# Decoder block: state-space scan, quantised expert MLP, top-2 expert mixture, layer normalisation

A Trainium2 kernel in raw Bass, and a series of changes to it. Each change is traced through the code, then its result is given.

The kernel runs a decoder block over B = 4 batches of 256 tokens, held as TT = 2 tiles of 128 tokens. The sync, tensor, scalar, Pool and vector engines each run their own instruction stream, and counting semaphores are all that orders one engine after another. Each compute engine's `body(b, m)` interleaves the scan and quantised expert of batch b with the routed experts of batch m; the Pool's loop calls it with m = b - 1, after a first part that handles batch 0. The gate and up products rotate through the banks of `ps_gu`, the down products accumulate in `ps_out`, and `ps_a`, `ps_b` and `ps_tr` are reused in turn for transposes and small products. Many waits within one engine go through chain semaphores such as `pool_chain`, which the helper `then` increments and awaits.

## The inputs

The reference program's inputs, by name, type and shape:

~~~text
x: float32 [4, 256, 256]
fside_BxS2xS2_0: float32 [4, 256, 256]
ctx_1024: float32 [4, 256, 128]
L0_attn_Lambda_unconstrained_re: float32 [32]
L0_attn_Lambda_im: float32 [32]
L0_attn_B_re: float32 [32, 256]
L0_attn_B_im: float32 [32, 256]
L0_attn_C_re: float32 [256, 32]
L0_attn_C_im: float32 [256, 32]
L0_attn_D: float32 [256]
L0_attn_log_Delta: float32 [64]
L0_ffn_gate_up_proj: float32 [8, 352, 256]
L0_ffn_down_proj: float32 [8, 256, 176]
L0_ffn_router_w: float32 [8, 256]
~~~

## The kernel

This version passes the check below. Parts that the changes do not touch are left out, as marked.

~~~python
from contextlib import ExitStack
import math
import concourse.bass as bass
from concourse import mybir
F32 = mybir.dt.float32
F32R = mybir.dt.float32r
BF16 = mybir.dt.bfloat16
I32 = mybir.dt.int32
U32 = mybir.dt.uint32
ALU = mybir.AluOpType
ACT = mybir.ActivationFunctionType
AX = mybir.AxisListType
P = 128
B = 4
S = 256
D = 256
TT = S // P
DC = D // P
HALF = 32
G4 = 4
I2 = 128
E = 8
H = 176
GU = 2 * H
EH = E * H
HC = EH // P
GUW = E * GU + E
SLOTS = TT * E
BANKS = 4
GROUPS = [(0, 4), (4, 8), (8, HC)]
EXPERTS_OF_GROUP = [-(-hi * P // H) for _, hi in GROUPS]
LN_EPS = 1e-5
SSM_EPS = 1e-4
NEG_BIAS = 0.01
Q_EPS = 1e-6
QMAX = 127.0
ROUND = 1.5 * 2.0 ** 23
ROUND13 = 1.5 * 2.0 ** 10
EULER = math.e
TWO_PI = 6.2831850
assert EH % P == 0 and GU <= 512
def decoder_block(nc, x, xT, wT, dwT, bT, c1, c2, params, d_rows, guT, dpT, out):
    with ExitStack() as ctx:
        def sb(name, shape, dt=F32):
            return ctx.enter_context(nc.sbuf_tensor(name, shape, dt))
        def sem(name):
            return ctx.enter_context(nc.semaphore(name))
        ps_gu = ctx.enter_context(nc.psum_tensor("ps_gu", [P, BANKS, 512], F32))
        ps_a = ctx.enter_context(nc.psum_tensor("ps_a", [P, 512], F32))
        ps_b = ctx.enter_context(nc.psum_tensor("ps_b", [P, 512], F32))
        ps_tr = ctx.enter_context(nc.psum_tensor("ps_tr", [P, 512], F32))
        ps_out = ctx.enter_context(nc.psum_tensor("ps_out", [P, 512], F32))
        u_tok = sb("u_tok", [P, TT, D])
        u_feat = sb("u_feat", [P, DC, S])
        w_feat = sb("w_feat", [P, DC, 2 * I2])
        dw_feat = sb("dw_feat", [P, D])
        bt = sb("bt", [P, DC, P])
        c1_raw, c2_raw = sb("c1_raw", [P, D]), sb("c2_raw", [P, D])
        cw1, cw2 = sb("cw1", [P, D]), sb("cw2", [P, D])
        d_raw, d_plus1 = sb("d_raw", [P, D]), sb("d_plus1", [P, D])
        par = sb("par", [P, 3])
        gu_raw = sb("gu_raw", [P, DC, GUW])
        gu_hi, gu_lo = sb("gu_hi", [P, DC, GUW], F32R), sb("gu_lo", [P, DC, GUW], F32R)
        dp_raw = sb("dp_raw", [P, HC, D])
        dp_hi, dp_lo = sb("dp_hi", [P, HC, D], F32R), sb("dp_lo", [P, HC, D], F32R)
        ident, ones = sb("ident", [P, P]), sb("ones", [P, P])
        times = sb("times", [P, S])
        expert_no = sb("expert_no", [P, E])
        minus_half, ln_eps = sb("minus_half", [P, TT]), sb("ln_eps", [P, TT])
        half_pair = sb("half_pair", [P, 2, DC])
        signs = sb("signs", [P, 3])
        euler = sb("euler", [P, 1])
        round_bias, unround_bias = sb("round_bias", [P, 1]), sb("unround_bias", [P, 1])
        sv = sb("sv", [P, 32])
        cyc = sb("cyc", [P, 6, S])
        cos_t, sin_t = sb("cos_t", [P, S]), sb("sin_t", [P, S])
        table_t, table = sb("table_t", [P, S]), sb("table", [P, S])
        v_in, z = sb("v_in", [P, S]), sb("z", [P, S])
        zc, zs = sb("zc", [P, S]), sb("zs", [P, S])
        u_res = sb("u_res", [P, TT, D])
        s1, x1 = sb("s1", [P, TT, D]), sb("x1", [P, TT, D])
        st1, mv1, rs1 = sb("st1", [P, TT, 6]), sb("mv1", [P, TT, 2]), sb("rs1", [P, 2, TT])
        amax_w, rec_w = sb("amax_w", [P, DC + 1]), sb("rec_w", [P, DC + 1])
        amax_x, ratio = sb("amax_x", [P, DC]), sb("ratio", [P, DC])
        smooth = sb("smooth", [P, 2, DC])
        xs, ws = sb("xs", [P, DC, S]), sb("ws", [P, DC, 2 * I2])
        qmax, qsc, qinv = sb("qmax", [P, 4]), sb("qsc", [P, 4]), sb("qinv", [P, 4])
        xq_r, wq_r = sb("xq_r", [P, TT, D]), sb("wq_r", [P, 2, D])
        xq, wq = sb("xq", [P, DC, S], BF16), sb("wq", [P, DC, 2 * I2], BF16)
        diag = sb("diag", [P, 2, P])
        scale_rows = sb("scale_rows", [P, S])
        gate, up, sgate, act2 = (sb(n, [P, S]) for n in ("gate", "up", "sgate", "act2"))
        amax_a, ratio2 = sb("amax_a", [P, 1]), sb("ratio2", [P, 1])
        smooth2 = sb("smooth2", [P, 2])
        as2, dws2 = sb("as2", [P, S]), sb("dws2", [P, D])
        qmax2, qsc2, qinv2 = sb("qmax2", [P, 4]), sb("qsc2", [P, 4]), sb("qinv2", [P, 4])
        aq_r, dq_r = sb("aq_r", [P, TT, I2]), sb("dq_r", [P, DC, I2])
        aq, dq = sb("aq", [P, S], BF16), sb("dq", [P, D], BF16)
        diag2 = sb("diag2", [P, 2, P])
        scale_rows2 = sb("scale_rows2", [P, D])
        y2, s2, x2 = sb("y2", [P, TT, D]), sb("s2", [P, TT, D]), sb("x2", [P, TT, D])
        st2, mv2, rs2 = sb("st2", [P, TT, 6]), sb("mv2", [P, TT, 2]), sb("rs2", [P, 2, TT])
        x2_hi, x2_lo = sb("x2_hi", [P, DC, S], F32R), sb("x2_lo", [P, DC, S], F32R)
        x2_res = sb("x2_res", [P, TT, D])
        logits, top = sb("logits", [P, TT, E]), sb("top", [P, TT, 8])
        top_at, top_no = sb("top_at", [P, TT, 8], U32), sb("top_no", [P, TT, 2])
        gap, half_tanh = sb("gap", [P, TT]), sb("half_tanh", [P, TT])
        share = sb("share", [P, 2, TT])
        one_hot = sb("one_hot", [P, TT, E])
        combine = sb("combine", [P, TT, E])
        sil = sb("sil", [P, BANKS, H])
        hid = sb("hid", [P, EH])
        hid_hi, hid_lo = sb("hid_hi", [P, HC, P], F32R), sb("hid_lo", [P, HC, P], F32R)
        s3, y3 = sb("s3", [P, D]), sb("y3", [P, TT, D])
        st3, mv3, rs3 = sb("st3", [P, 6]), sb("mv3", [P, 2]), sb("rs3", [P, 2])
        l_par, l_bt, l_c, l_d, l_gu, l_dp = (sem(n) for n in ("l_par", "l_bt", "l_c", "l_d", "l_gu", "l_dp"))
        l_uf, l_ut, l_w, l_dw = (sem(n) for n in ("l_uf", "l_ut", "l_w", "l_dw"))
        consts_ready, cw_ready, weights_hi, weights_lo = (
            sem(n) for n in ("consts_ready", "cw_ready", "weights_hi", "weights_lo"))
        delta_ready, ln_ready, decay_log_ready, decay_ready, cycles_ready, trig_ready, table_ready = (
            sem(n) for n in ("delta_ready", "ln_ready", "decay_log_ready", "decay_ready", "cycles_ready",
                             "trig_ready", "table_ready"))
        dve_chain, act_chain, pool_chain = sem("dve_chain"), sem("act_chain"), sem("pool_chain")
        dve_ffn_chain = sem("dve_ffn_chain")
        (p_done, z_ready, zc_ready, zs_ready, y_done, ures_ready, var1_ready, rstd1_ready, x1_ready, x1T_done,
         w_max_done, ratio_ready, smooth_ready, xs_ready, ws_ready, xsT_done, wsT_done, qsc_ready, diag_ready,
         xqr_ready, wqr_ready, xqT_done, wqT_done, xq_ready, wq_ready, h_done, rows_done, rows_ready,
         gate_ready, sgate_ready, ratio2_ready, smooth2_ready, as2_ready, as2T_done, dws2T_done, qsc2_ready,
         diag2_ready, aqr_ready, dqr_ready, aqT_done, dqT_done, aq_ready, dq_ready, out2_done, rows2_done,
         rows2_ready, var2_ready, rstd2_ready, x2_ready, x2T_done, x2hi_ready, x2lo_ready, x2res_ready,
         logits_done, gap_ready, tanh_ready) = (sem(n) for n in (
             "p_done z_ready zc_ready zs_ready y_done ures_ready var1_ready rstd1_ready x1_ready x1T_done "
             "w_max_done ratio_ready smooth_ready xs_ready ws_ready xsT_done wsT_done qsc_ready diag_ready "
             "xqr_ready wqr_ready xqT_done wqT_done xq_ready wq_ready h_done rows_done rows_ready "
             "gate_ready sgate_ready ratio2_ready smooth2_ready as2_ready as2T_done dws2T_done qsc2_ready "
             "diag2_ready aqr_ready dqr_ready aqT_done dqT_done aq_ready dq_ready out2_done rows2_done "
             "rows2_ready var2_ready rstd2_ready x2_ready x2T_done x2hi_ready x2lo_ready x2res_ready "
             "logits_done gap_ready tanh_ready").split())
        gu_done, sil_ready, hid_ready = sem("gu_done"), sem("sil_ready"), sem("hid_ready")
        hidT_done, hid_hi_ready, hid_lo_ready = (
            sem(n) for n in ("hidT_done", "hid_hi_ready", "hid_lo_ready"))
        moe_done, moe_read, var3_ready, rstd3_ready, y3_ready = (
            sem(n) for n in ("moe_done", "moe_read", "var3_ready", "rstd3_ready", "y3_ready"))
        stored = [sem("stored0"), sem("stored1")]
        NG = len(GROUPS)
        def first(b):
            return isinstance(b, int) and b == 0
        block = ctx.enter_context(nc.Block())
        @block.sync
        def _(sp):
            def load(b):
                if not first(b):
                    sp.wait_ge(p_done, b)
                sp.dma_start(u_feat[:], xT[b].rearrange("(c p) s -> p c s", p=P)).then_inc(l_uf, 16)
                if first(b):
                    sp.dma_start(bt[:], bT.rearrange("(c p) m -> p c m", p=P)).then_inc(l_bt, 16)
                if not first(b):
                    sp.wait_ge(ures_ready, b)
# ... lines 159 to 169 left out
            def store(b, t):
                sp.wait_ge(y3_ready, b * TT + t + 1)
                sp.dma_start(out[b, t * P:(t + 1) * P], y3[:, t]).then_inc(stored[t], 16)
# ... lines 173 to 187 left out
        def _(pe):
            def split_matmul(dst, l_hi, l_lo, r_hi, r_lo, start, stop):
                pe.matmul(dst, l_hi, r_hi, start=start, stop=False)
                pe.matmul(dst, l_hi, r_lo, start=False, stop=False)
                return pe.matmul(dst, l_lo, r_hi, start=False, stop=stop)
            def gate_up(b, k):
                t, e = divmod(k, E)
                if k == 0:
                    pe.wait_ge(x2hi_ready, b + 1)
                    pe.wait_ge(x2lo_ready, b + 1)
                if k >= BANKS:
                    pe.wait_ge(hid_ready, b * SLOTS + k - BANKS + 1)
                for c in range(DC):
                    tok, col = slice(t * P, (t + 1) * P), slice(e * GU, (e + 1) * GU)
                    last = split_matmul(ps_gu[:, k % BANKS, 0:GU], x2_hi[:, c, tok], x2_lo[:, c, tok],
                                        gu_hi[:, c, col], gu_lo[:, c, col], c == 0, c == DC - 1)
                last.then_inc(gu_done, 1)
# ... lines 205 to 214 left out
            def down(b, t, g):
# ... lines 216 to 219 left out
                for c in range(lo, hi):
                    last = split_matmul(ps_out[:, 0:D], hid_hi[:, c], hid_lo[:, c], dp_hi[:, c], dp_lo[:, c],
                                        c == 0, c == HC - 1)
                if g == NG - 1:
                    last.then_inc(moe_done, 1)
            def transpose_to(dst, src, done):
                for i, block_ in enumerate(src):
                    last = pe.transpose(dst[:, i * P:(i + 1) * P], block_, ident[:])
                last.then_inc(done, 1)
            def blocks(a, rows, cols):
                return [a[:, r, c * P:(c + 1) * P] for c in range(cols) for r in range(rows)]
            def row_broadcast(dst, dg, done):
                for i in range(2):
                    last = pe.matmul(dst[:, i * P:(i + 1) * P], ones[:], dg[:, i], start=True, stop=True)
                last.then_inc(done, 1)
            def state_in(b):
# ... lines 236 to 249 left out
            def x1_transpose(b):
                pe.wait_ge(x1_ready, b + 1)
                transpose_to(ps_a, blocks(x1, TT, DC), x1T_done)
            def smooth_transpose(b):
                pe.wait_ge(xs_ready, b + 1)
                transpose_to(ps_b, blocks(xs, DC, TT), xsT_done)
                pe.wait_ge(ws_ready, b + 1)
                transpose_to(ps_a, blocks(ws, DC, 2), wsT_done)
            def quant_transpose(b):
                pe.wait_ge(xqr_ready, b + 1)
                transpose_to(ps_b, blocks(xq_r, TT, DC), xqT_done)
                pe.wait_ge(wqr_ready, b + 1)
                transpose_to(ps_a, blocks(wq_r, 2, DC), wqT_done)
            def expert_in(b):
# ... lines 264 to 269 left out
                last.then_inc(h_done, 1)
                pe.wait_ge(diag_ready, b + 1)
                row_broadcast(ps_a, diag, rows_done)
            def smooth2_transpose(b):
                pe.wait_ge(as2_ready, b + 1)
                transpose_to(ps_a, [as2[:, t * P:(t + 1) * P] for t in range(TT)], as2T_done)
                transpose_to(ps_b, [dws2[:, c * P:(c + 1) * P] for c in range(DC)], dws2T_done)
            def quant2_transpose(b):
                pe.wait_ge(aqr_ready, b + 1)
                transpose_to(ps_a, [aq_r[:, t] for t in range(TT)], aqT_done)
                pe.wait_ge(dqr_ready, b + 1)
                transpose_to(ps_b, [dq_r[:, c] for c in range(DC)], dqT_done)
            def expert_out(b):
# ... lines 283 to 287 left out
                last.then_inc(out2_done, 1)
                pe.wait_ge(diag2_ready, b + 1)
                row_broadcast(ps_b, diag2, rows2_done)
            def x2_transpose(b):
                pe.wait_ge(x2_ready, b + 1)
                transpose_to(ps_b, blocks(x2, TT, DC), x2T_done)
# ... lines 294 to 302 left out
            def body(b, m):
                for k in range(SLOTS):
                    if m is not None:
                        gate_up(m, k)
                        if k == 3:
                            hid_transpose(m, 0, 0)
                        if k == 6:
                            hid_transpose(m, 0, 1)
                        if k == 7:
                            down(m, 0, 0)
                        if k == 8:
                            hid_transpose(m, 0, 2)
                        if k == 9:
                            down(m, 0, 1)
                        if k == 11:
                            down(m, 0, 2)
                            hid_transpose(m, 1, 0)
                        if k == 14:
                            hid_transpose(m, 1, 1)
                    if b is not None:
                        if k == 0:
                            state_in(b)
                        if k == 2:
                            state_out(b)
                        if k == 4:
                            x1_transpose(b)
                        if k == 6:
                            smooth_transpose(b)
                        if k == 8:
                            quant_transpose(b)
                        if k == 9:
                            expert_in(b)
                        if k == 12:
                            smooth2_transpose(b)
                        if k == 13:
                            quant2_transpose(b)
                        if k == 14:
                            expert_out(b)
                if b is not None:
                    x2_transpose(b)
                if m is not None:
                    down(m, 1, 0)
                    hid_transpose(m, 1, 2)
                    down(m, 1, 1)
                if b is not None:
                    router(b)
                if m is not None:
                    down(m, 1, 2)
# ... lines 351 to 370 left out
        def _(act):
            steps = [0]
            def then(ins):
                steps[0] += 1
                ins.then_inc(act_chain, 1)
                act.wait_ge(act_chain, steps[0])
            def silu(b, k):
                act.wait_ge(gu_done, b * SLOTS + k + 1)
                act.activation(sil[:, k % BANKS], ps_gu[:, k % BANKS, 0:H], ACT.Silu).then_inc(sil_ready, 1)
            def hid_hi_copy(b, t, g):
                lo, hi = GROUPS[g]
                act.wait_ge(hidT_done, b * TT * NG + t * NG + g + 1)
                act.activation(hid_hi[:, lo:hi], ps_tr[:, 0:(hi - lo) * P].rearrange("p (c m) -> p c m", m=P),
                               ACT.Copy).then_inc(hid_hi_ready, 1)
            def smooth_x(b):
                act.wait_ge(smooth_ready, b + 1)
                for c in range(DC):
                    last = act.activation(xs[:, c], ps_a[:, c * S:(c + 1) * S], ACT.Copy,
                                          scale=smooth[:, 1, c:c + 1])
                last.then_inc(xs_ready, 1)
            def quant_x(b):
                act.wait_ge(qsc_ready, b + 1)
                for t in range(TT):
                    last = act.activation(xq_r[:, t], ps_b[:, t * D:(t + 1) * D], ACT.Identity,
                                          scale=qinv[:, t:t + 1], bias=round_bias[:])
                last.then_inc(xqr_ready, 1)
            def unround_x(b):
                act.wait_ge(xqT_done, b + 1)
                act.activation(xq[:], ps_b[:].rearrange("p (c s) -> p c s", c=DC), ACT.Identity,
                               bias=unround_bias[:]).then_inc(xq_ready, 1)
            def rows_copy(b):
                act.wait_ge(rows_done, b + 1)
                act.activation(scale_rows[:], ps_a[:, 0:S], ACT.Copy).then_inc(rows_ready, 1)
            def expert_silu(b):
                act.wait_ge(gate_ready, b + 1)
                act.activation(sgate[:], gate[:], ACT.Silu).then_inc(sgate_ready, 1)
            def quant_a(b):
                act.wait_ge(qsc2_ready, b + 1)
                for t in range(TT):
                    last = act.activation(aq_r[:, t], ps_a[:, t * I2:(t + 1) * I2], ACT.Identity,
                                          scale=qinv2[:, t:t + 1], bias=round_bias[:])
                last.then_inc(aqr_ready, 1)
            def unround_a(b):
                act.wait_ge(aqT_done, b + 1)
                act.activation(aq[:], ps_a[:, 0:S], ACT.Identity, bias=unround_bias[:]).then_inc(aq_ready, 1)
            def rows2_copy(b):
                act.wait_ge(rows2_done, b + 1)
                act.activation(scale_rows2[:], ps_b[:, 0:D], ACT.Copy).then_inc(rows2_ready, 1)
# ... lines 419 to 424 left out
            def gap_tanh(b):
                act.wait_ge(gap_ready, b + 1)
                act.activation(half_tanh[:], gap[:], ACT.Tanh, scale=0.5).then_inc(tanh_ready, 1)
            def body(b, m):
                for k in range(SLOTS):
                    if m is not None:
                        if k > 0:
                            silu(m, k - 1)
                        if k == 5:
                            hid_hi_copy(m, 0, 0)
                        if k == 8:
                            hid_hi_copy(m, 0, 1)
                        if k == 10:
                            hid_hi_copy(m, 0, 2)
                        if k == 13:
                            hid_hi_copy(m, 1, 0)
                    if b is not None:
                        if k == 6:
                            smooth_x(b)
                        if k == 8:
                            quant_x(b)
                        if k == 9:
                            unround_x(b)
                        if k == 10:
                            rows_copy(b)
                        if k == 11:
                            expert_silu(b)
                        if k == 13:
                            quant_a(b)
                        if k == 14:
                            unround_a(b)
                        if k == 15:
                            rows2_copy(b)
                if m is not None:
                    silu(m, SLOTS - 1)
                    hid_hi_copy(m, 1, 1)
                if b is not None:
                    x2_hi_copy(b)
                if m is not None:
                    hid_hi_copy(m, 1, 2)
                if b is not None:
                    gap_tanh(b)
# ... lines 467 to 491 left out
        def _(pool):
            steps = [0]
            def then(ins):
                steps[0] += 1
                ins.then_inc(pool_chain, 1)
                pool.wait_ge(pool_chain, steps[0])
            def restart():
                pool.sem_clear(pool_chain)
                steps[0] = 0
# ... lines 501 to 507 left out
            def zs_product(b):
                pool.wait_ge(z_ready, b + 1)
                pool.tensor_tensor(zs[:], z[:], sin_t[:], ALU.mult).then_inc(zs_ready, 1)
            def rstd(n, var_ready, mv, rs, ready):
                pool.wait_ge(var_ready, n)
                then(pool.tensor_tensor(rs[:, 0], mv[:, :, 1], ln_eps[:], ALU.add))
                pool.tensor_tensor(rs[:, 1], rs[:, 0], minus_half[:], ALU.pow).then_inc(ready, 1)
            def smoothing(b):
                pool.wait_ge(ratio_ready, b + 1)
                for i in range(2):
                    last = pool.tensor_tensor(smooth[:, i], ratio[:], half_pair[:, i], ALU.pow)
                last.then_inc(smooth_ready, 1)
            def smoothing2(b):
                pool.wait_ge(ratio2_ready, b + 1)
                for i in range(2):
                    last = pool.tensor_tensor(smooth2[:, i:i + 1], ratio2[:], half_pair[:, i, 0:1], ALU.pow)
                last.then_inc(smooth2_ready, 1)
            def diagonals(n, sc_ready, sc, dg, ready):
                pool.wait_ge(sc_ready, n)
                for i in range(2):
                    last = pool.tensor_tensor(dg[:, i], ident[:], sc[:, i:i + 1].broadcast_to([P, P]), ALU.mult)
                last.then_inc(ready, 1)
            def keep_x2(b):
                pool.wait_ge(x2_ready, b + 1)
                if not first(b):
                    pool.wait_ge(moe_read, TT * b)
                pool.tensor_tensor(x2_res[:], x2[:], ones[:, 0:1].broadcast_to([P, TT, D]),
                                   ALU.mult).then_inc(x2res_ready, 1)
            def rstd_out(b, t):
                pool.wait_ge(var3_ready, b * TT + t + 1)
                then(pool.tensor_tensor(rs3[:, 0:1], mv3[:, 1:2], ln_eps[:, 0:1], ALU.add))
                pool.tensor_tensor(rs3[:, 1:2], rs3[:, 0:1], minus_half[:, 0:1], ALU.pow).then_inc(rstd3_ready, 1)
            def stage_tail(b):
                smoothing(b)
                diagonals(b + 1, qsc_ready, qsc[:, 0:2], diag, diag_ready)
                smoothing2(b)
            def body(b, m):
                if b is not None:
                    residual(b)
                    zs_product(b)
                    rstd(b + 1, var1_ready, mv1, rs1, rstd1_ready)
                    stage_tail(b)
                if m is not None:
                    rstd_out(m, 0)
                if b is not None:
                    diagonals(b + 1, qsc2_ready, qsc2[:, 2:4], diag2, diag2_ready)
                    rstd(b + 1, var2_ready, mv2, rs2, rstd2_ready)
                if m is not None:
                    rstd_out(m, 1)
                if b is not None:
                    keep_x2(b)
            pool.memset(euler[:], EULER)
            pool.memset(minus_half[:], -0.5)
            pool.memset(ln_eps[:], LN_EPS)
            pool.memset(half_pair[:, 0], 0.5)
            pool.memset(half_pair[:, 1], -0.5)
            pool.memset(round_bias[:], ROUND)
            pool.memset(unround_bias[:], -ROUND)
            then(pool.memset(ones[:], 1.0))
            for g, (c_sign, a_re, a_im) in enumerate(((2.0, 1.0, 0.0), (-2.0, 1.0, 0.0),
                                                      (2.0, 0.0, -1.0), (-2.0, 0.0, 1.0))):
                rows = slice(g * HALF, (g + 1) * HALF)
                pool.memset(signs[rows, 0:1], c_sign)
                pool.memset(signs[rows, 1:2], a_re)
                then(pool.memset(signs[rows, 2:3], a_im))
            pool.iota(times[:], [[1, S]], base=0, channel_multiplier=0, allow_small_or_imprecise_dtypes=True)
            pool.iota(expert_no[:], [[1, E]], base=0, channel_multiplier=0, allow_small_or_imprecise_dtypes=True)
            then(pool.memset(ident[:], 0.0))
            pool.affine_select(out=ident[:], in_=ident[:], compare_op=ALU.not_equal, fill=1.0, base=0,
                               pattern=[[-1, P]], channel_multiplier=1).then_inc(consts_ready, 1)
            pool.wait_ge(consts_ready, 1)
            pool.wait_ge(l_par, 16)
            pool.tensor_tensor(sv[:, 3:4], euler[:], par[:, 2:3], ALU.pow).then_inc(delta_ready, 1)
            pool.wait_ge(decay_log_ready, 1)
            pool.tensor_tensor(sv[:, 7:8], euler[:], sv[:, 6:7], ALU.pow).then_inc(decay_ready, 1)
            pool.wait_ge(l_d, 16)
            then(pool.tensor_scalar(d_plus1[:], d_raw[:], 1.0, 1.0, ALU.mult, ALU.add))
            pool.wait_ge(l_c, 32)
            pool.tensor_scalar(cw1[:], c1_raw[:], signs[:, 0:1], 1.0, ALU.mult, ALU.mult)
            pool.tensor_scalar(cw2[:], c2_raw[:], -2.0, 1.0, ALU.mult, ALU.mult).then_inc(cw_ready, 1)
            residual(0)
            zs_product(0)
            rstd(1, var1_ready, mv1, rs1, rstd1_ready)
            pool.wait_ge(weights_hi, 1)
            for c in range(DC):
                pool.tensor_tensor(gu_lo[:, c, 0:GUW // 2], gu_raw[:, c, 0:GUW // 2],
                                   gu_hi[:, c, 0:GUW // 2], ALU.subtract)
            smoothing(0)
            for c in range(DC):
                last = pool.tensor_tensor(gu_lo[:, c, GUW // 2:], gu_raw[:, c, GUW // 2:],
                                          gu_hi[:, c, GUW // 2:], ALU.subtract)
            last.then_inc(weights_lo, 1)
            diagonals(1, qsc_ready, qsc[:, 0:2], diag, diag_ready)
            smoothing2(0)
            diagonals(1, qsc2_ready, qsc2[:, 2:4], diag2, diag2_ready)
            rstd(1, var2_ready, mv2, rs2, rstd2_ready)
            pool.wait_ge(weights_hi, 2)
            pool.tensor_tensor(dp_lo[:], dp_raw[:], dp_hi[:], ALU.subtract).then_inc(weights_lo, 1)
            keep_x2(0)
            restart()
            with pool.Fori(1, B) as b:
                body(b, b - 1)
                restart()
            body(None, B - 1)
        @block.vector
        def _(dve):
            steps = [0]
            def then(ins):
                steps[0] += 1
                ins.then_inc(dve_chain, 1)
                dve.wait_ge(dve_chain, steps[0])
            def restart():
                dve.sem_clear(dve_chain)
                steps[0] = 0
            def hidden(b, k):
                t, e = divmod(k, E)
                dve.wait_ge(sil_ready, b * SLOTS + k + 1)
                group = {0: 0, 2: 1, 5: 2}.get(e)
                if group is not None and t > 0:
                    dve.wait_ge(hidT_done, b * TT * NG + (t - 1) * NG + group + 1)
                dve.scalar_tensor_tensor(hid[:, e * H:(e + 1) * H], sil[:, k % BANKS], combine[:, t, e:e + 1],
                                         ps_gu[:, k % BANKS, H:GU], ALU.mult, ALU.mult).then_inc(hid_ready, 1)
            def hid_lo_sub(b, t, g):
                lo, hi = GROUPS[g]
                dve.wait_ge(hid_hi_ready, b * TT * NG + t * NG + g + 1)
                dve.tensor_tensor(hid_lo[:, lo:hi], ps_tr[:, 0:(hi - lo) * P].rearrange("p (c m) -> p c m", m=P),
                                  hid_hi[:, lo:hi], ALU.subtract).then_inc(hid_lo_ready, 1)
            def moe_sum(b, t):
                dve.wait_ge(moe_done, b * TT + t + 1)
                dve.wait_ge(x2res_ready, b + 1)
                ins = dve.tensor_tensor(s3[:], ps_out[:, 0:D], x2_res[:, t], ALU.add)
                ins.then_inc(moe_read, 1)
                dve.wait_ge(moe_read, b * TT + t + 1)
                then(dve.bn_stats(st3[:], s3[:]))
                dve.bn_aggr(mv3[:], st3[:]).then_inc(var3_ready, 1)
            def moe_norm(b, t):
                dve.wait_ge(rstd3_ready, b * TT + t + 1)
                if not first(b):
                    dve.wait_ge(stored[t], 16 * b)
                dve.tensor_scalar(y3[:, t], s3[:], mv3[:, 0:1], rs3[:, 1:2], ALU.subtract,
                                  ALU.mult).then_inc(y3_ready, 1)
            def weight_max(b):
                dve.wait_ge(l_w, 16 * (b + 1))
                dve.wait_ge(l_dw, 16 * (b + 1))
                dve.tensor_reduce(amax_w[:, 0:DC], w_feat[:], AX.X, ALU.max, apply_absolute_value=True)
                then(dve.tensor_reduce(amax_w[:, DC:DC + 1], dw_feat[:], AX.X, ALU.max, apply_absolute_value=True))
                then(dve.tensor_scalar(amax_w[:], amax_w[:], Q_EPS, None, ALU.max))
                then(dve.reciprocal(rec_w[:], amax_w[:]))
            def state_scan(b):
                dve.wait_ge(p_done, b + 1)
                then(dve.tensor_tensor(v_in[:], ps_a[:, 0:S], table[:], ALU.mult))
                if not first(b):
                    dve.wait_ge(zs_ready, b)
                dve.tensor_tensor_scan(z[:], sv[:, 7:8].broadcast_to([P, S]), v_in[:], 0.0, ALU.mult,
                                       ALU.add).then_inc(z_ready, 1)
                dve.wait_ge(z_ready, b + 1)
                dve.tensor_tensor(zc[:], z[:], cos_t[:], ALU.mult).then_inc(zc_ready, 1)
            def statistics(s, st, mv, ready):
                for t in range(TT):
                    last = dve.bn_stats(st[:, t], s[:, t])
                then(last)
                for t in range(TT):
                    last = dve.bn_aggr(mv[:, t], st[:, t])
                last.then_inc(ready, 1)
            def state_sum(b):
                dve.wait_ge(y_done, b + 1)
                dve.wait_ge(ures_ready, b + 1)
                then(dve.tensor_tensor(s1[:], ps_b[:].rearrange("p (t d) -> p t d", t=TT), u_res[:], ALU.add))
                statistics(s1, st1, mv1, var1_ready)
            def x1_norm(b):
# ... lines 678 to 688 left out
            def smooth_w(b):
                dve.wait_ge(smooth_ready, b + 1)
                for c in range(DC):
                    last = dve.tensor_scalar(ws[:, c], w_feat[:, c], smooth[:, 0, c:c + 1], None, ALU.mult)
                last.then_inc(ws_ready, 1)
            def quant_scales(b):
# ... lines 695 to 698 left out
                then(dve.tensor_reduce(qmax[:, 2:4], ps_a[:].rearrange("p (t d) -> p t d", t=2), AX.X, ALU.max,
                                       apply_absolute_value=True))
                then(dve.tensor_scalar(qsc[:], qmax[:], Q_EPS, 1.0 / QMAX, ALU.max, ALU.mult))
                dve.reciprocal(qinv[:], qsc[:]).then_inc(qsc_ready, 1)
            def quant_w(b):
                dve.wait_ge(qsc_ready, b + 1)
                for h in range(2):
                    last = dve.tensor_scalar(wq_r[:, h], ps_a[:, h * D:(h + 1) * D], qinv[:, 2 + h:3 + h], ROUND,
                                             ALU.mult, ALU.add)
                last.then_inc(wqr_ready, 1)
            def unround_w(b):
                dve.wait_ge(wqT_done, b + 1)
                dve.tensor_scalar(wq[:], ps_a[:].rearrange("p (c s) -> p c s", c=DC), -ROUND, None,
                                  ALU.add).then_inc(wq_ready, 1)
            def gate_up_scale(b):
                dve.wait_ge(h_done, b + 1)
                dve.wait_ge(rows_ready, b + 1)
                dve.scalar_tensor_tensor(gate[:], ps_b[:, 0:S], qsc[:, 2:3], scale_rows[:], ALU.mult,
                                         ALU.mult).then_inc(gate_ready, 1)
                then(dve.scalar_tensor_tensor(up[:], ps_b[:, S:2 * S], qsc[:, 3:4], scale_rows[:], ALU.mult,
                                              ALU.mult))
            def expert_act(b):
# ... lines 721 to 725 left out
            def smooth2_both(b):
                dve.wait_ge(smooth2_ready, b + 1)
                dve.tensor_scalar(as2[:], act2[:], smooth2[:, 1:2], None, ALU.mult)
                dve.tensor_scalar(dws2[:], dw_feat[:], smooth2[:, 0:1], None, ALU.mult).then_inc(as2_ready, 1)
            def quant_scales2(b):
# ... lines 731 to 734 left out
                then(dve.tensor_reduce(qmax2[:, 2:4], ps_b[:, 0:D].rearrange("p (t d) -> p t d", t=2), AX.X,
                                       ALU.max, apply_absolute_value=True))
                then(dve.tensor_scalar(qsc2[:], qmax2[:], Q_EPS, 1.0 / QMAX, ALU.max, ALU.mult))
                dve.reciprocal(qinv2[:], qsc2[:]).then_inc(qsc2_ready, 1)
                dve.wait_ge(qsc2_ready, b + 1)
                for c in range(DC):
                    last = dve.tensor_scalar(dq_r[:, c], ps_b[:, c * I2:(c + 1) * I2], qinv2[:, 2 + c:3 + c],
                                             ROUND, ALU.mult, ALU.add)
                last.then_inc(dqr_ready, 1)
            def unround_dw(b):
                dve.wait_ge(dqT_done, b + 1)
                dve.tensor_scalar(dq[:], ps_b[:, 0:D], -ROUND, None, ALU.add).then_inc(dq_ready, 1)
            def expert_sum(b):
                dve.wait_ge(out2_done, b + 1)
                dve.wait_ge(rows2_ready, b + 1)
                for t in range(TT):
                    last = dve.scalar_tensor_tensor(y2[:, t], ps_a[:, t * D:(t + 1) * D], qsc2[:, t:t + 1],
                                                    scale_rows2[:], ALU.mult, ALU.mult)
                then(last)
                then(dve.tensor_tensor(s2[:], y2[:], x1[:], ALU.add))
                statistics(s2, st2, mv2, var2_ready)
            def x2_norm(b):
# ... lines 757 to 763 left out
            def x2_lo_sub(b):
                dve.wait_ge(x2hi_ready, b + 1)
                dve.tensor_tensor(x2_lo[:], ps_b[:].rearrange("p (c s) -> p c s", c=DC), x2_hi[:],
                                  ALU.subtract).then_inc(x2lo_ready, 1)
# ... lines 768 to 778 left out
            def route_shares(b):
                dve.wait_ge(tanh_ready, b + 1)
                dve.tensor_scalar(share[:, 0], half_tanh[:], 0.5, 0.5, ALU.mult, ALU.add)
                then(dve.tensor_scalar(share[:, 1], half_tanh[:], -0.5, 0.5, ALU.mult, ALU.add))
                for t in range(TT):
                    dve.tensor_scalar(combine[:, t], expert_no[:], top_no[:, t, 0:1], share[:, 0, t:t + 1],
# ... lines 785 to 787 left out
                then(last)
                then(dve.tensor_tensor(combine[:], combine[:], one_hot[:], ALU.add))
            def body(b, m):
                for k in range(SLOTS):
# ... lines 792 to 853 left out
            def column(i):
                return sv[:, i:i + 1]
            def tables():
# ... lines 857 to 859 left out
                then(dve.tensor_scalar(column(8), lam_im, delta, 1.0 / (2 * math.pi), ALU.mult, ALU.mult))
                then(dve.tensor_scalar(column(9), column(8), ROUND, ROUND, ALU.add, ALU.subtract))
                then(dve.tensor_tensor(column(10), column(8), column(9), ALU.subtract))
                then(dve.tensor_scalar(column(11), column(10), ROUND13, ROUND13, ALU.add, ALU.subtract))
                then(dve.tensor_tensor(column(12), column(10), column(11), ALU.subtract))
                dve.wait_ge(consts_ready, 1)
                then(dve.tensor_scalar(cyc[:, 0], times[:], column(11), None, ALU.mult))
                then(dve.tensor_scalar(cyc[:, 1], cyc[:, 0], ROUND, ROUND, ALU.add, ALU.subtract))
                then(dve.tensor_tensor(cyc[:, 2], cyc[:, 0], cyc[:, 1], ALU.subtract))
                then(dve.scalar_tensor_tensor(cyc[:, 3], times[:], column(12), cyc[:, 2], ALU.mult, ALU.add))
                dve.tensor_scalar(cyc[:, 0], cyc[:, 3], ROUND, ROUND, ALU.add, ALU.subtract)
                then(dve.tensor_scalar(cyc[:, 1], cyc[:, 3], 0.25, None, ALU.add))
                dve.tensor_tensor(cyc[:, 4], cyc[:, 3], cyc[:, 0], ALU.subtract)
                then(dve.tensor_scalar(cyc[:, 2], cyc[:, 1], ROUND, ROUND, ALU.add, ALU.subtract))
                dve.tensor_tensor(cyc[:, 5], cyc[:, 1], cyc[:, 2], ALU.subtract).then_inc(cycles_ready, 1)
                dve.wait_ge(ln_ready, 1)
                then(dve.tensor_scalar(column(4), x_re, 0.0, column(2), ALU.max, ALU.add))
                then(dve.tensor_scalar(column(5), column(4), SSM_EPS, NEG_BIAS, ALU.add, ALU.add))
                dve.tensor_scalar(column(6), column(5), delta, -1.0, ALU.mult, ALU.mult).then_inc(decay_log_ready, 1)
                then(dve.tensor_tensor(column(13), lam_im, lam_im, ALU.mult))
                then(dve.scalar_tensor_tensor(column(14), column(5), column(5), column(13), ALU.mult, ALU.add))
                then(dve.reciprocal(column(15), column(14)))
                dve.tensor_scalar(column(16), column(5), column(15), -1.0, ALU.mult, ALU.mult)
# ... lines 883 to 889 left out
                then(dve.tensor_scalar(column(21), column(19), c_1, column(17), ALU.mult, ALU.subtract))
                dve.scalar_tensor_tensor(column(22), column(19), s_1, column(20), ALU.mult, ALU.add)
                then(dve.scalar_tensor_tensor(column(23), column(18), s_1, column(21), ALU.mult, ALU.subtract))
                dve.tensor_tensor(column(24), column(22), signs[:, 1:2], ALU.mult)
                then(dve.tensor_tensor(column(25), column(22), signs[:, 2:3], ALU.mult))
                dve.scalar_tensor_tensor(column(26), column(23), signs[:, 2:3], column(24), ALU.mult, ALU.add)
                then(dve.scalar_tensor_tensor(column(27), column(23), signs[:, 1:2], column(25), ALU.mult,
                                              ALU.subtract))
                then(dve.tensor_scalar(table_t[:], cos_t[:], column(26), None, ALU.mult))
                then(dve.scalar_tensor_tensor(table[:], sin_t[:], column(27), table_t[:], ALU.mult, ALU.add))
            tables()
            weight_max(0)
# ... lines 902 to 924 left out
def kernel(x, fside_BxS2xS2_0, ctx_1024, L0_attn_Lambda_unconstrained_re, L0_attn_Lambda_im, L0_attn_B_re,
# ... lines 926 to 936 left out
    arrays = {
# ... lines 938 to 944 left out
        "params": np.tile(rows, (G4, 1)),
        "d_rows": np.tile(np.asarray(L0_attn_D)[None, :], (P, 1)),
# ... lines 947 to 949 left out
    nc = bacc.Bacc("TRN2", target_bir_lowering=False, num_devices=1)
    ins, args = {}, {}
    for name, a in arrays.items():
        a = np.ascontiguousarray(a)
        ins[f"in_{name}"] = a
        args[name] = nc.dram_tensor(f"in_{name}", a.shape, mybir.dt.from_np(a.dtype), kind="ExternalInput").ap()
    args["out"] = nc.dram_tensor("out", (B, S, D), F32, kind="ExternalOutput").ap()
    decoder_block(nc, **args)
    r = run_bass_kernel_spmd(nc, [ins], core_ids=[0])
    return r.results[0]["out"]
~~~

## The check

Each version is built for the chip and then run in the instruction-level simulator with its race detector on. The run must end, and the outputs must be finite and agree with the reference within bounds. A version can fail by a data race (a PSUM bank conflict among them), a semaphore race, a deadlock, NaN or inf, wrong values, a read of memory that it has not written, or a refusal by the build. The simulator fills memory that was never written with NaN and refuses most reads of bytes that still belong to an earlier tile.

## Change 1, to the kernel above

~~~diff
--- before.py
+++ after.py
@@ -597,9 +597,9 @@
                 last = pool.tensor_tensor(gu_lo[:, c, GUW // 2:], gu_raw[:, c, GUW // 2:],
                                           gu_hi[:, c, GUW // 2:], ALU.subtract)
             last.then_inc(weights_lo, 1)
-            diagonals(1, qsc_ready, qsc[:, 0:2], diag, diag_ready)
+            diagonals(1, qsc_ready, qsc, diag, diag_ready)
             smoothing2(0)
-            diagonals(1, qsc2_ready, qsc2[:, 2:4], diag2, diag2_ready)
+            diagonals(1, qsc2_ready, qsc2, diag2, diag2_ready)
             rstd(1, var2_ready, mv2, rs2, rstd2_ready)
             pool.wait_ge(weights_hi, 2)
             pool.tensor_tensor(dp_lo[:], dp_raw[:], dp_hi[:], ALU.subtract).then_inc(weights_lo, 1)
~~~

The change passes whole qsc and whole qsc2 to the two diagonals calls before the Pool loop, where column slices were passed. Two things are to be checked: whether diag is built from the qsc columns that scale_rows must carry into gate_up_scale, and whether diag2 is built from the qsc2 columns that scale_rows2 must carry into expert_sum for the first batch.

`diagonals` reads its argument only as `sc[:, i:i+1]` for i = 0 and 1, so it always takes the first two columns. For `qsc` these are the token scales: `quant_x` uses `qinv[:, t:t+1]`, while `quant_w` uses `qinv[:, 2 + h:3 + h]`. `gate_up_scale` applies columns 2 and 3 per partition and expects the token scales in `scale_rows`. Whole `qsc` yields the same columns 0 and 1, so `diag` is right.

In `qsc2`, columns 2 and 3 come from the transposed down weights in `ps_b`, and `dq_r[:, c]` is quantised with `qinv2[:, 2 + c:3 + c]`. `expert_sum` already multiplies by `qsc2[:, t:t + 1]`, the token scale, so `scale_rows2` must carry columns 2 and 3. Whole `qsc2` puts columns 0 and 1 into `diag2`, and `row_broadcast` spreads those along the row. For output column c * 128 + m, the factor is `qsc2[m, c]` instead of `qsc2[m, 2 + c]`.

This call serves count 1, batch 0. Its `y2` is wrong, and `s2` carries the error on to the output.

Verdict: it gives wrong values.

Result: the version gave wrong values.

~~~text
output 0 (4, 256, 256): relative error 2.827e-01 (under 2e-2 is asked for); farthest at (0, 4, 48): 1.656264305114746 for -2.3410918712615967
~~~

## Change 2, to the kernel above

~~~diff
--- before.py
+++ after.py
@@ -539,7 +539,7 @@
                 pool.tensor_tensor(rs3[:, 1:2], rs3[:, 0:1], minus_half[:, 0:1], ALU.pow).then_inc(rstd3_ready, 1)
             def stage_tail(b):
                 smoothing(b)
-                diagonals(b + 1, qsc_ready, qsc[:, 0:2], diag, diag_ready)
+                diagonals(b + 1, qsc_ready, qsc, diag, diag_ready)
                 smoothing2(b)
             def body(b, m):
                 if b is not None:
@@ -550,7 +550,7 @@
                 if m is not None:
                     rstd_out(m, 0)
                 if b is not None:
-                    diagonals(b + 1, qsc2_ready, qsc2[:, 2:4], diag2, diag2_ready)
+                    diagonals(b + 1, qsc2_ready, qsc2, diag2, diag2_ready)
                     rstd(b + 1, var2_ready, mv2, rs2, rstd2_ready)
                 if m is not None:
                     rstd_out(m, 1)
~~~

The change passes whole qsc in stage_tail and whole qsc2 in the Pool body to diagonals, where column slices were passed. Two things are to be checked: whether diag2 is built from the qsc2 columns that scale_rows2 must carry into expert_sum in the looped batches, and whether diag is built from the qsc columns that scale_rows must carry into gate_up_scale.

`diagonals` builds `dg[:, i]` from `sc[:, i:i+1]` with i = 0 and 1. Given whole `qsc2`, it takes columns 0 and 1, which belong to the tokens: `quant_a` multiplies by `qinv2[:, t:t + 1]`. The down weights are quantised with `qinv2[:, 2 + c:3 + c]`, so `expert_sum` must undo two scales. It takes the token scale from `qsc2[:, t:t + 1]` and the weight scale from `scale_rows2`, which `row_broadcast` fills from `diag2`. With the new argument both factors are token scales, and the weight scale in columns 2 and 3 is never applied.

The call stands in the Pool body, which `pool.Fori(1, B)` runs for b = 1, 2 and 3; batch 0 uses the separate call before the loop. So `y2` of batches 1 to 3 is wrong, and `s2`, `x2` and everything after them inherit it.

In `stage_tail`, whole `qsc` still gives columns 0 and 1. These are the token scales that `scale_rows` must hold beside `qsc[:, 2:3]` and `qsc[:, 3:4]` in `gate_up_scale`, so `diag` is right.

Verdict: it gives wrong values.

Result: the version gave wrong values.

~~~text
output 0 (4, 256, 256): relative error 4.700e-01 (under 2e-2 is asked for); farthest at (1, 186, 146): -4.5902838706970215 for 1.0317901372909546
~~~

## Change 3, to the kernel above

~~~diff
--- before.py
+++ after.py
@@ -563,7 +563,7 @@
             pool.memset(half_pair[:, 1], -0.5)
             pool.memset(round_bias[:], ROUND)
             pool.memset(unround_bias[:], -ROUND)
-            then(pool.memset(ones[:], 1.0))
+            pool.memset(ones[:], 1.0)
             for g, (c_sign, a_re, a_im) in enumerate(((2.0, 1.0, 0.0), (-2.0, 1.0, 0.0),
                                                       (2.0, 0.0, -1.0), (-2.0, 0.0, 1.0))):
                 rows = slice(g * HALF, (g + 1) * HALF)
~~~

The change issues the Pool memset of ones without then, so it neither increments pool_chain nor is followed by its own wait. Two things are to be checked: whether the memset of ones is ordered before every read of ones, in row_broadcast and keep_x2, and whether each later pool_chain wait names a count that the remaining increments reach exactly when its instruction has completed.

After the memset of `ones`, the Pool queue holds twelve memsets of `signs`, four of them through `then`, the two iotas, the chained memset of `ident`, and the `affine_select` that raises `consts_ready`, for which the Pool itself waits. The Trainium skill's page on the GPSIMD engine says that a core starts an instruction after finishing its share of the one before, and that an instruction completes only when all eight cores are done. `row_broadcast` reads `ones` on PE after `diag_ready` or `diag2_ready`, which a much later Pool instruction raises, so every core's share of the memset lies behind it. `keep_x2` reads `ones[:, 0:1]` on the partitions that the same core wrote, with all these waits in between. Both reads are ordered. The dropped wait also covered the seven memsets before it; the Pool's `consts_ready` wait covers those in the same way, and no Pool semaphore that another engine awaits is raised before `consts_ready`.

`then` raises `steps[0]` only together with an increment of `pool_chain`. The four `signs` memsets now wait for 1 to 4, `ident` for 5 and `d_plus1` for 6. Each wait precedes the next increment, so each count can come only from its own instruction. No wait names the dropped increment, and `restart` clears a settled semaphore.

Verdict: it passes the check.

Result: the version passed the check.
